# A change to a kernel

A Trainium2 kernel in raw Bass. Each change is traced through the code before it is run; then its result is given, and at the end why.

## The inputs

From the reference program:

~~~python
kernel_name = 'mk_decoder_preln_d1_seqx_r8_5eba38'
~~~

The reference program's inputs, by name, type and shape:

~~~text
x: float32 [2, 256, 512]
ctx_4096: float32 [2, 512, 512]
L0_attn_norm_w: float32 [512]
L0_attn_in_proj_w: float32 [18560, 512]
L0_attn_conv_w: float32 [10240, 4]
L0_attn_conv_b: float32 [10240]
L0_attn_dt_bias: float32 [128]
L0_attn_A_log: float32 [128]
L0_attn_Dp: float32 [128]
L0_attn_gnorm_w: float32 [8192]
L0_attn_out_proj_w: float32 [512, 8192]
L0_xattn_x1_scale: float32 [1]
L0_xattn_x1_zp: float32 [1]
L0_xattn_x2_scale: float32 [1]
L0_xattn_x2_zp: float32 [1]
L0_ffn_W: float32 [512, 512]
L0_ffn_b: float32 [512]
L0_ffn_A: float32 [512, 32]
L0_ffn_Bmat: float32 [32, 512]
L0_ffn_LiMEs: float32 [8, 32]
~~~

## The kernel

This version passes the check below. Parts that the changes do not touch are left out, as marked.

~~~python
import concourse.bass as bass
from concourse import mybir
from contextlib import ExitStack
D = 512
B, S = 2, 256
T = B * S
P = 128
TT = T // P
KT = D // P
HEADS, HD, GROUPS = 128, 64, 8
INNER = HEADS * HD
PAIRS = INNER // P
PPG = PAIRS // GROUPS
TAPS = 4
W_IN = 2 * KT * P
W_ALL = W_IN + D
N_PAR = 8
W_ROW = W_ALL + N_PAR
BC_W = 2 * KT * P
BC_ROW = BC_W + 2 * (TAPS + 1)
CTX = 512
EXPERTS, RANK = 8, 32
GATE = RANK + EXPERTS
MJ = S + P
EPS, EPS_RMS, EPS_G = 1e-5, 1e-5, 1e-5
CENTRE = 128.0
ROUND = 1.5 * 2.0 ** 23
OUT_SCALE = 16.0 / RANK
WARM_UP = 40
def late(count):
    return not isinstance(count, int) or count > 0
def build(nc, x_d, ctx_d, wdt_d, dtpar_d, normw_d, wmain_d, wbc_d, quant_d, wffn_d, ffnb_d,
          gate_d, bmat_d, limes_d, limest_d, out_d):
    f32, f32r, bf16 = mybir.dt.float32, mybir.dt.float32r, mybir.dt.bfloat16
    ALU, ACT, AX = mybir.AluOpType, mybir.ActivationFunctionType, mybir.AxisListType
    ds = bass.ds
    with ExitStack() as ctx:
        def sb(name, shape, dt=f32):
            return ctx.enter_context(nc.sbuf_tensor(name, shape, dt))
        def sem(name):
            return ctx.enter_context(nc.semaphore(name))
        cs_dram = nc.dram_tensor("cs_rows", [HEADS, T], f32).ap()
# ... lines 43 to 46 left out
        cs_tok = sb("cs_tok", [P, TT, HEADS])
        w_raw = sb("w_raw", [P, 4, W_ROW])
        win_hi = sb("win_hi", [P, 2, W_IN], f32r)
        win_lo = sb("win_lo", [P, 2, W_IN], f32r)
        wout_hi = sb("wout_hi", [P, 4, D], f32r)
        wout_lo = sb("wout_lo", [P, 4, D], f32r)
        bc_raw = sb("bc_raw", [P, BC_ROW])
        wbc_hi = sb("wbc_hi", [P, BC_W], f32r)
        wbc_lo = sb("wbc_lo", [P, BC_W], f32r)
        csb = sb("csb", [P, 4, 2, T])
        decay = sb("decay", [P, 2, B, 2, MJ])
        cs_own = sb("cs_own", [P, 2, TT, 2])
        cbm = sb("cbm", [P, B, MJ])
        conv = sb("conv", [P, T])
        conv_bc = sb("conv_bc", [P, T])
        hidT = sb("hidT", [P, 2, T])
        gate = sb("gate", [P, 2, T])
        bcT = sb("bcT", [P, 2, T])
        hid_dt = sb("hid_dt", [P, 2, TT, P])
# ... lines 66 to 95 left out
        lnr = sb("lnr", [P, 2, TT])
        biasb = sb("biasb", [P, D])
        odd = sb("odd", [P, 1])
        limes = sb("limes", [EXPERTS, RANK])
        limesT = sb("limesT", [RANK, EXPERTS])
        ffn_small = sb("ffn_small", [P, 9, TT, EXPERTS])
        ffn_one = sb("ffn_one", [P, 8, TT])
        normed = decay[:].rearrange("p r b h m -> p (r b h m)")[:, 0:TT * D].rearrange("p (t d) -> p t d", t=TT)
        hnorm = w_raw[:, 2:4].rearrange("p r w -> p (r w)")[:, 0:TT * D].rearrange("p (t d) -> p t d", t=TT)
        wdt = csb[:, 0].rearrange("p h t -> p (h t)")[:, 0:KT * P]
        residual = (yg[:, 0, :], yg[:, 1, :], sq[:, 0, :], sq[:, 1, :])
        wdt_hi, wdt_lo = y_hi[:, 0, :], y_lo[:, 0, :]
        dtT, csT = csb[:, 1, 0, :], csb[:, 1, 1, :]
        tmpA, tmpB, tmpC, onesT = csb[:, 2, 0, :], csb[:, 2, 1, :], csb[:, 3, 0, :], csb[:, 3, 1, :]
        qscaled = csb[:].rearrange("p r h t -> p (r h t)")[:, 0:TT * D].rearrange("p (t d) -> p t d", t=TT)
        ctxsum = csb[:].rearrange("p r h t -> p (r h t)")[:, TT * D:(TT + B) * D].rearrange("p (b d) -> p b d", b=B)
        qT = hidT[:].rearrange("p r t -> p (r t)").bitcast(bf16).rearrange("p (t d) -> p t d", t=TT)
        qround = gate[:].rearrange("p r t -> p (r t)").bitcast(bf16).rearrange("p (t d) -> p t d", t=TT)
        identb = sb("identb", [P, P], bf16)
        xT_hi, xT_lo = wout_hi, wout_lo
        zh = v[0:GATE, :]
        zp = conv[0:RANK, :]
        wT = conv_bc[0:EXPERTS, :]
        bmat = sqacc[0:RANK, :]
        zst = y_hi[0:3 * RANK, 0, :]
        bst = y_lo[0:3 * RANK, 0, :]
        def ctxq(n):
            return ctx_raw[:, n - 1, :].bitcast(bf16)[:, 0:D] if n else ctx_first[:]
        def wffn(k, lower):
            if k < 2:
                return (wbc_lo if lower else wbc_hi)[:, k * D:(k + 1) * D]
            return (wffn_lo if lower else wffn_hi)[:, (k - 2) * D:(k - 1) * D]
        ps_out = ctx.enter_context(nc.psum_tensor("ps_out", [P, TT, D], f32))
        ps_h = ctx.enter_context(nc.psum_tensor("ps_h", [P, T], f32))
        ps_z = ctx.enter_context(nc.psum_tensor("ps_z", [P, T], f32))
        ps_y = ctx.enter_context(nc.psum_tensor("ps_y", [P, T], f32))
        ps_t = ctx.enter_context(nc.psum_tensor("ps_t", [P, T], f32))
        work = (ps_h, ps_z, ps_y, ps_t)
        x_in = [sem(f"x_in{t}") for t in range(TT)]
        wdt_in, pre_in, qpar_in, ctx_in = sem("wdt_in"), sem("pre_in"), sem("qpar_in"), sem("ctx_in")
        cs_out = sem("cs_out")
        w_in = [sem(f"w_in{i}") for i in range(4)]
        csb_in = [sem(f"csb_in{i}") for i in range(4)]
        bc_in, ffn_in, bmat_in, stored = sem("bc_in"), sem("ffn_in"), sem("bmat_in"), sem("stored")
        pre_dve, pre_act, pre_pool, pre_pe = sem("pre_dve"), sem("pre_act"), sem("pre_pool"), sem("pre_pe")
        pe_hid, pe_gate, pe_bc, pe_cb = sem("pe_hid"), sem("pe_gate"), sem("pe_bc"), sem("pe_cb")
        pe_tr, pe_y, pe_out, pe_ss = sem("pe_tr"), sem("pe_y"), sem("pe_out"), sem("pe_ss")
        act_tap, act_hid, act_gate = sem("act_tap"), sem("act_hid"), sem("act_gate")
        act_tapbc, act_bc, act_exp = sem("act_tapbc"), sem("act_bc"), sem("act_exp")
        act_yhi, act_sq = sem("act_yhi"), sem("act_sq")
        dve_conv, dve_convbc, dve_hiddt = sem("dve_conv"), sem("dve_convbc"), sem("dve_hiddt")
        low_win, low_wout, low_wbc, dve_cb = sem("low_win"), sem("low_wout"), sem("low_wbc"), sem("dve_cb")
        dve_m, dve_v, dve_yg, dve_ylo = sem("dve_m"), sem("dve_v"), sem("dve_yg"), sem("dve_ylo")
        dve_ms, dve_acc, dve_sub = sem("dve_ms"), sem("dve_acc"), sem("dve_sub")
        pool_win, pool_wout, pool_wbc = sem("pool_win"), sem("pool_wout"), sem("pool_wbc")
        pool_own, pool_sq, pool_rstd = sem("pool_own"), sem("pool_sq"), sem("pool_rstd")
        act_ctx, dve_ctx, dve_half = sem("act_ctx"), sem("dve_ctx"), sem("dve_half")
        c_mm, c_sum, r_sum, r_add = sem("c_mm"), sem("c_sum"), sem("r_sum"), sem("r_add")
        bst_done, bstlo_done, gate_split, gate_low = sem("bst_done"), sem("bstlo_done"), sem("gate_split"), sem("gate_low")
        ln_step, ln_var, ln_root, ln_out = sem("ln_step"), sem("ln_var"), sem("ln_root"), sem("ln_out")
        q_scaled, q_step, q_round = sem("q_scaled"), sem("q_step"), sem("q_round")
        q_tr, q_copy, x_shift = sem("q_tr"), sem("q_copy"), sem("x_shift")
        x_mm, x_add, n_tr, n_hi, n_lo = sem("x_mm"), sem("x_add"), sem("n_tr"), sem("n_hi"), sem("n_lo")
        g_mm, g_copy, bias_add = sem("g_mm"), sem("g_copy"), sem("bias_add")
        mix_dve, mix_act, mix_pool, mix_pe = sem("mix_dve"), sem("mix_act"), sem("mix_pool"), sem("mix_pe")
        d_mm, y_done, h_turned = sem("d_mm"), sem("y_done"), sem("h_turned")
        def slots(eng, slot):
            for k in range(PPG):
                slot(eng, k, 0, k, True, False)
            with eng.Fori(1, GROUPS - 1) as g:
                for k in range(PPG):
                    slot(eng, PPG * g + k, g, k, False, False)
            for k in range(PPG):
                slot(eng, PPG * (GROUPS - 1) + k, GROUPS - 1, k, False, True)
        block = ctx.enter_context(nc.Block())
        @block.sync
        def _(eng):
            for t in range(TT):
                eng.dma_start(acc[:, t, :], x_d[t // 2, (t % 2) * P:(t % 2 + 1) * P, :]).then_inc(x_in[t], 16)
            eng.dma_start(wdt, wdt_d).then_inc(wdt_in, 16)
            eng.dma_start(normw[:], normw_d).then_inc(pre_in, 16)
            eng.dma_start(dtpar[:], dtpar_d).then_inc(pre_in, 16)
            eng.dma_start(bc_raw[:], wbc_d[0]).then_inc(bc_in, 16)
            eng.dma_start(w_raw[:, 0, :], wmain_d[0]).then_inc(w_in[0], 16)
            eng.dma_start(w_raw[:, 1, :], wmain_d[1]).then_inc(w_in[1], 16)
            eng.dma_start(qpar[:], quant_d.rearrange("a n -> (a n)").partition_broadcast(P)).then_inc(qpar_in, 16)
            eng.dma_start(ctx_raw[:], ctx_d.rearrange("b (k p) d -> p (b k) d", p=P)).then_inc(ctx_in, 16)
            eng.dma_start(biasb[:], ffnb_d.rearrange("a n -> (a n)").partition_broadcast(P)).then_inc(ffn_in, 16)
            eng.dma_start(gate_raw[:], gate_d).then_inc(ffn_in, 16)
            eng.dma_start(limes[:], limes_d).then_inc(ffn_in, 16)
            eng.dma_start(limesT[:], limest_d).then_inc(ffn_in, 16)
            eng.wait_ge(pre_dve, DVE_CS)
            eng.dma_start(cs_dram, csT).then_inc(cs_out, 16)
            eng.wait_ge(cs_out, 16)
            def slot(eng, s, g, k, first, last):
                r = k % 4
                if not (first and k < 2):
                    if late(s - 3):
                        eng.wait_ge(dve_ylo, s - 3)
                    eng.dma_start(w_raw[:, r, :], wmain_d[s]).then_inc(w_in[r], 16)
                if first and k == 1:
                    eng.wait_ge(pre_pe, PE_TOK)
                if late(s - 3):
                    eng.wait_ge(dve_sub, 8 * s - 24)
                eng.dma_start(csb[:, r].rearrange("p h t -> p (h t)"),
                              cs_dram[ds(2 * s, 2), :].rearrange("h t -> (h t)").partition_broadcast(P)
                              ).then_inc(csb_in[r], 16)
                if k == 1:
                    eng.wait_ge(act_bc, 2 * g + 2)
                    if last:
                        eng.dma_start(bc_raw[:, 0:BC_W], wffn_d[:, 0:2 * D]).then_inc(bc_in, 16)
                    else:
                        eng.dma_start(bc_raw[:], wbc_d[g + 1]).then_inc(bc_in, 16)
                if last and k == 6:
                    eng.wait_ge(low_wbc, GROUPS + 1)
                    eng.dma_start(bc_raw[:, 0:BC_W], wffn_d[:, 2 * D:]).then_inc(bc_in, 16)
# ... lines 212 to 219 left out
        def _(eng):
# ... lines 221 to 236 left out
            eng.tensor_tensor(rstd[:], ms[:], half_neg[:], ALU.pow).then_inc(pre_pool, 1)
            def split_in(r4, r2):
                eng.tensor_scalar(win_hi[:, r2, :], w_raw[:, r4, 0:W_IN], 1.0, 0.0, ALU.mult,
                                  ALU.add).then_inc(pool_win, 1)
            def split_out(r4):
                eng.tensor_scalar(wout_hi[:, r4, :], w_raw[:, r4, W_IN:W_ALL], 1.0, 0.0,
                                  ALU.mult, ALU.add).then_inc(pool_wout, 1)
            def lower_in(r4, r2, n):
                eng.wait_ge(pool_win, n)
                eng.tensor_tensor(win_lo[:, r2, :], w_raw[:, r4, 0:W_IN], win_hi[:, r2, :].bitcast(f32),
                                  ALU.subtract).then_inc(low_win, 1)
            def lower_out(r4, n):
                eng.wait_ge(pool_wout, n)
                eng.tensor_tensor(wout_lo[:, r4, :], w_raw[:, r4, W_IN:W_ALL], wout_hi[:, r4, :].bitcast(f32),
                                  ALU.subtract).then_inc(low_wout, 1)
            def lower_bc(n):
                eng.wait_ge(pool_wbc, n)
                eng.tensor_tensor(wbc_lo[:], bc_raw[:, 0:BC_W], wbc_hi[:].bitcast(f32),
                                  ALU.subtract).then_inc(low_wbc, 1)
            eng.wait_ge(bc_in, 16)
            eng.tensor_scalar(wbc_hi[:], bc_raw[:, 0:BC_W], 1.0, 0.0, ALU.mult, ALU.add).then_inc(pool_wbc, 1)
# ... lines 258 to 263 left out
            for t in range(TT):
                eng.wait_ge(pre_dve, DVE_HT + t + 1)
                eng.tensor_tensor(acc[:, t, :], acc[:, t, :], residual[t], ALU.add).then_inc(pre_pool, 1)
            eng.wait_ge(pre_act, ACT_TOK)
            def own_sums(s, r2):
                eng.tensor_copy(cs_own[:, r2], cs_tok[:, :, ds(2 * s, 2)]).then_inc(pool_own, 1)
            own_sums(0, 0)
            def slot(eng, s, g, k, first, last):
# ... lines 272 to 275 left out
                    if first and 0 < k < 3:
                        eng.wait_ge(pe_gate, s)
                    if late(s - 2):
                        eng.wait_ge(pe_out, s - 2)
                if k == 4:
                    eng.wait_ge(bc_in, 16 * (g + 2))
                    eng.wait_ge(pe_bc, 2 * g + 2)
                if not (last and k == PPG - 1):
                    if late(s):
                        eng.wait_ge(dve_sub, 8 * s)
                    own_sums(s + 1, 1 - r2)
                if not (last and k == PPG - 1):
                    split_in(n4, (k + 1) % 2)
                    split_out(n4)
                    lower_in(n4, (k + 1) % 2, s + 2)
                    lower_out(n4, s + 2)
                if k == 4:
                    eng.tensor_scalar(wbc_hi[:], bc_raw[:, 0:BC_W], 1.0, 0.0, ALU.mult, ALU.add).then_inc(pool_wbc, 1)
                    lower_bc(g + 2)
                sum_squares(s, g, k, first)
                if k == 1 and not first:
                    eng.wait_ge(dve_ms, g)
                    eng.tensor_tensor(rstd[:], ms[:], half_neg[:], ALU.pow).then_inc(pool_rstd, 1)
            def sum_squares(s, g, k, first):
                if k == 1 or (first and k == 0):
                    return
                eng.wait_ge(act_sq, s)
                if k == 2:
                    if late(g):
                        eng.wait_ge(pe_ss, g)
                    eng.tensor_tensor(sqacc[:], sq[:, 0, :], sq[:, 1, :], ALU.add).then_inc(pool_sq, 1)
                else:
                    eng.wait_ge(pool_sq, (PPG - 1) * g + k - 2 if k else (PPG - 1) * (g - 1) + PPG - 2)
                    eng.tensor_tensor(sqacc[:], sqacc[:], sq[:, (k - 1) % 2, :], ALU.add).then_inc(pool_sq, 1)
            slots(eng, slot)
            eng.wait_ge(bc_in, 16 * (GROUPS + 2))
            eng.tensor_scalar(wffn_hi[:], bc_raw[:, 0:BC_W], 1.0, 0.0, ALU.mult, ALU.add).then_inc(pool_wbc, 1)
            eng.wait_ge(dve_ms, GROUPS)
            eng.tensor_tensor(rstd[:], ms[:], half_neg[:], ALU.pow).then_inc(pool_rstd, 1)
            def root(r, t):
                eng.wait_ge(ln_var, TT * r + t + 1)
                eng.tensor_tensor(lnr[:, r, t:t + 1], lnv[:, r, t:t + 1], half_neg[:, 0:1],
                                  ALU.pow).then_inc(ln_root, 1)
            def shift(t):
                eng.wait_ge(c_sum, 2)
                eng.wait_ge(r_add, t + 1)
                eng.tensor_tensor(qscaled[:, t, :], qscaled[:, t, :], ctxsum[:, t // 2, :], ALU.add).then_inc(x_shift, 1)
            def add_bias(t):
                eng.wait_ge(ffn_in, 64)
                eng.wait_ge(ln_out, TT + t + 1)
                eng.tensor_tensor(acc[:, t, :], acc[:, t, :], biasb[:], ALU.add).then_inc(bias_add, 1)
# ... lines 327 to 346 left out
        def _(eng):
            eng.wait_ge(wdt_in, 16)
            eng.activation(wdt_hi, wdt, ACT.Copy).then_inc(pre_act, 1)
            eng.wait_ge(pre_in, 32)
            for k in range(KT):
                eng.wait_ge(pre_pe, k + 1)
                eng.activation(hT_hi[:, k, :], ps_out[:, k, :], ACT.Identity, scale=normw[:, k:k + 1]).then_inc(pre_act, 1)
            eng.wait_ge(pre_dve, DVE_ABS)
            eng.activation(tmpA, tmpA, ACT.Exp, scale=-1.0).then_inc(pre_act, 1)
            eng.activation(negA[:], dtpar[:, 1:2], ACT.Exp).then_inc(pre_act, 1)
            def tap_bc(which, g, bank, out):
                base = BC_W + which * (TAPS + 1)
                eng.wait_ge(pe_bc, 2 * g + which + 1)
                if late(2 * g):
                    eng.wait_ge(act_bc, 2 * g + which)
                eng.activation(out, bank[:], ACT.Identity, bias=bc_raw[:, base + TAPS:base + TAPS + 1],
                               scale=bc_raw[:, base + TAPS - 1:base + TAPS]).then_inc(act_tapbc, 1)
            def silu_bc(which, g, src):
                eng.wait_ge(dve_convbc, 6 * g + 3 * which + 3)
                if late(2 * g):
                    eng.wait_ge(pe_cb, 2 * g)
                eng.activation(bcT[:, which, :], src, ACT.Silu).then_inc(act_bc, 1)
            def tap(s, g, k):
                r4 = k % 4
                eng.wait_ge(pe_hid, s + 1)
                eng.wait_ge(w_in[r4], 16 * (2 * g + k // 4 + 1))
                if late(s):
                    eng.wait_ge(act_hid, s)
                eng.activation(conv[:], ps_h[:], ACT.Identity, bias=w_raw[:, r4, W_ALL + 4:W_ALL + 5],
                               scale=w_raw[:, r4, W_ALL + 3:W_ALL + 4]).then_inc(act_tap, 1)
            eng.wait_ge(pre_dve, DVE_ONEP)
            eng.activation(tmpC, tmpB, ACT.Ln).then_inc(pre_act, 1)
            tap_bc(0, 0, ps_z, conv_bc[:])
            tap_bc(1, 0, ps_y, gate[:, 1, :])
            tap(0, 0, 0)
            silu_bc(0, 0, conv_bc[:])
            def slot(eng, s, g, k, first, last):
                if k == 0 and first:
                    eng.wait_ge(pre_pe, PE_TOK - 1)
                    eng.activation(dt_tok[:].rearrange("p t h -> p (t h)"), ps_out[:, 0, :], ACT.Copy).then_inc(pre_act, 1)
                    eng.wait_ge(pre_pe, PE_TOK)
                    eng.activation(cs_tok[:].rearrange("p t h -> p (t h)"), ps_out[:, 1, :], ACT.Copy).then_inc(pre_act, 1)
                    silu_bc(1, g, gate[:, 1, :])
                    hidden(s, k)
                    gates(s, k)
                    decays(s, k)
                    return
                if k == 0:
                    tap_bc(1, g, ps_z, conv_bc[:])
                    silu_bc(1, g, conv_bc[:])
                if k == PPG - 1 and not last:
                    tap_bc(0, g + 1, ps_z, conv_bc[:])
                    silu_bc(0, g + 1, conv_bc[:])
                tap(s, g, k)
                decays(s, k)
                hidden(s, k)
                gates(s, k)
                finish_y(s, g, k, first)
                if first:
                    scale_context(k - 1)
                if last and k == 4:
                    scale_context(PPG - 1)
            def decays(s, k):
                eng.wait_ge(dve_sub, 8 * s + 8)
                eng.activation(decay[:, k % 2].rearrange("p b h m -> p (b h m)"),
                               decay[:, k % 2].rearrange("p b h m -> p (b h m)"), ACT.Exp).then_inc(act_exp, 1)
            def hidden(s, k):
                eng.wait_ge(dve_conv, 3 * s + 3)
                if late(s - 1):
                    eng.wait_ge(dve_v, s - 1)
                eng.activation(hidT[:, k % 2, :], conv[:], ACT.Silu).then_inc(act_hid, 1)
            def gates(s, k):
                eng.wait_ge(pe_gate, s + 1)
                if late(s - 1):
                    eng.wait_ge(dve_yg, s - 1)
                eng.activation(gate[:, k % 2, :], ps_z[:], ACT.Silu).then_inc(act_gate, 1)
            def scale_context(k):
                if k == 0:
                    eng.wait_ge(ctx_in, 16)
                    eng.wait_ge(dve_half, 6)
                eng.activation(ctx_raw[:, k, :], ctx_raw[:, k, :], ACT.Identity, bias=qpar[:, 3:4],
                               scale=qinv[:, 1:2]).then_inc(act_ctx, 1)
            def finish_y(s, g, k, first):
                q2, q4 = (k - 1) % 2, (k - 1) % 4
                eng.wait_ge(dve_yg, s)
                if late(s - 2):
                    eng.wait_ge(pe_out, s - 2)
                eng.activation(y_hi[:, q2, :], yg[:, q2, :], ACT.Copy,
                               scale=w_raw[:, q4, W_ALL + 6:W_ALL + 7]).then_inc(act_yhi, 1)
                if not (first and k < 3):
                    gs, ks = (g, k - 3) if k >= 3 else (g - 1, k - 3 + PPG)
                    eng.wait_ge(pool_sq, (PPG - 1) * gs + max(ks, 1))
                eng.activation(sq[:, q2, :], yg[:, q2, :], ACT.Square).then_inc(act_sq, 1)
            slots(eng, slot)
            finish_y(PAIRS, GROUPS, 0, False)
            eng.wait_ge(ffn_in, 64)
            eng.activation(gate_hi[:], gate_raw[:], ACT.Copy).then_inc(gate_split, 1)
            def column_sums(b):
                eng.wait_ge(c_mm, b + 1)
                eng.wait_ge(dve_sub, 8 * PAIRS)
                eng.activation(ctxsum[:, b, :], work[2 + b][:], ACT.Identity, bias=qcon[:, 3:4],
                               scale=qcon[:, 0:1]).then_inc(c_sum, 1)
            def shifted(t):
                eng.wait_ge(x_mm, t + 1)
                eng.activation(rowsum[:, t:t + 1], ps_out[:, t, D // 2:D // 2 + 1], ACT.Copy,
                               scale=qcon[:, 1:2]).then_inc(r_sum, 1)
                eng.wait_ge(r_sum, t + 1)
                eng.wait_ge(q_round, t + 1)
                eng.activation(qscaled[:, t, :], work[t][:], ACT.Identity, bias=rowsum[:, t:t + 1]).then_inc(r_add, 1)
            def scaled(t):
                eng.wait_ge(ln_out, t + 1)
                eng.wait_ge(dve_sub, 8 * PAIRS)
                eng.activation(qscaled[:, t, :], normed[:, t, :], ACT.Identity, bias=qpar[:, 1:2],
                               scale=qinv[:, 0:1]).then_inc(q_scaled, 1)
            def q_turned(t):
                eng.wait_ge(q_tr, t + 1)
                eng.wait_ge(dve_v, PAIRS)
                eng.activation(qT[:, t, :], ps_out[:, t, :].bitcast(bf16)[:, 0:D], ACT.Copy).then_inc(q_copy, 1)
            def n_upper(t):
                eng.wait_ge(n_tr, t + 1)
                eng.activation(xT_hi[:, t, :], ps_out[:, t, :], ACT.Copy).then_inc(n_hi, 1)
            column_sums(0)
            column_sums(1)
# ... lines 470 to 483 left out
            eng.wait_ge(bmat_in, 16)
            eng.wait_ge(dve_ylo, PAIRS)
            eng.wait_ge(pe_out, PAIRS)
            eng.activation(bst[0:RANK, :], bmat, ACT.Copy).then_inc(bst_done, 1)
            eng.activation(bst[2 * RANK:3 * RANK, :], bmat, ACT.Copy).then_inc(bst_done, 1)
            def gate_copy(t):
                eng.wait_ge(g_mm, t + 1)
                eng.activation(zh[:, t * P:(t + 1) * P], ps_out[0:GATE, t, 0:P], ACT.Copy).then_inc(g_copy, 1)
            gate_copy(0)
            n_upper(2)
# ... lines 494 to 497 left out
            eng.wait_ge(mix_dve, MIX_LOGITS)
            eng.activation(ffn_small[:, 3], ffn_small[:, 2], ACT.Exp).then_inc(mix_act, 1)
            eng.wait_ge(mix_dve, MIX_THRESH)
            eng.activation(ffn_small[:, 6], ffn_small[:, 5], ACT.Exp, scale=-2.0).then_inc(mix_act, 1)
            eng.wait_ge(mix_pe, 2)
            eng.activation(wT, ps_out[0:EXPERTS, 1, :], ACT.Copy).then_inc(mix_act, 1)
# ... lines 504 to 507 left out
        def _(eng):
            n_pre = [0]
            def pre(ins):
                n_pre[0] += 1
                ins.then_inc(pre_dve, 1)
# ... lines 513 to 550 left out
            pre(eng.scalar_tensor_tensor(out=tmpA, in0=tmpB, scalar=-1.0, in1=tmpA, op0=ALU.add, op1=ALU.subtract))
            def convolve(out, src, w, done, count):
                src_b = src.rearrange("p (b t) -> p b t", b=B)
                out_b = out.rearrange("p (b t) -> p b t", b=B)
                for n, back in enumerate((1, 2, 3)):
                    if n:
                        eng.wait_ge(done, count + n)
                    eng.scalar_tensor_tensor(out=out_b[:, :, back:], in0=src_b[:, :, 0:S - back],
                                             scalar=w[:, TAPS - 1 - back:TAPS - back], in1=out_b[:, :, back:],
                                             op0=ALU.mult, op1=ALU.add).then_inc(done, 1)
            def conv_group(which, g, bank, out):
                base = BC_W + which * (TAPS + 1)
                eng.wait_ge(act_tapbc, 2 * g + which + 1)
                convolve(out, bank[:], bc_raw[:, base:base + TAPS], dve_convbc, 6 * g + 3 * which)
            eng.wait_ge(pre_act, 8)
            eng.wait_ge(pre_dve, n_pre[0])
            pre(eng.tensor_tensor(tmpC, tmpC, tmpA, ALU.subtract))
            eng.wait_ge(pre_dve, n_pre[0])
            pre(eng.scalar_tensor_tensor(out=dtT, in0=dtT, scalar=0.0, in1=tmpC, op0=ALU.max, op1=ALU.add))
            eng.wait_ge(pre_dve, n_pre[0])
            eng.wait_ge(pre_act, 7)
            pre(eng.tensor_scalar(tmpA, dtT, negA[:], -1.0, ALU.mult, ALU.mult))
            eng.wait_ge(pre_dve, n_pre[0])
# ... lines 574 to 578 left out
            def slot(eng, s, g, k, first, last):
                r2 = k % 2
                if not (first and k == 0):
                    scale_hidden(s, k)
                if k == 2 and not first:
                    add_group(g - 1)
                if k == PPG - 1 and not last:
                    conv_group(0, g + 1, ps_z, conv_bc[:])
                if k == 0:
                    conv_group(1, g, *((ps_y, gate[:, 1, :]) if first else (ps_z, conv_bc[:])))
                if first and k == 0:
                    conv_hidden(s, k)
                exponents(s, g, k)
                if k == 0:
                    if late(s):
                        eng.wait_ge(dve_m, s)
                    eng.wait_ge(pe_cb, 2 * g + 1)
                    eng.tensor_tensor(cbm[:, 1, :], (ps_y if first else ps_z)[:, 0:MJ], causal[:], ALU.mult).then_inc(dve_cb, 1)
                    eng.wait_ge(pe_cb, 2 * g + 2)
                    eng.tensor_tensor(cbm[:, 0, :], ps_t[:, 0:MJ], causal[:], ALU.mult).then_inc(dve_cb, 1)
                if not (first and k == 0):
                    conv_hidden(s, k)
                if k == 1 and not first:
                    mean_squares(g - 1)
                if first and k == 1:
                    eng.wait_ge(pre_pool, 11 + TT)
                if not (first and k == 0):
                    combine(s, k)
                eng.wait_ge(act_exp, s + 1)
                if k == 0:
                    eng.wait_ge(dve_cb, 2 * g + 2)
                eng.tensor_tensor(decay[:, r2], decay[:, r2], cbm[:].unsqueeze(2).broadcast_to([P, B, 2, MJ]),
                                  ALU.mult).then_inc(dve_m, 1)
                if not (first and k == 0):
                    lower_y(s, k)
                if first and k == 0:
                    constants()
                if first and k >= 2:
                    quantise_context(k - 2)
                if last and k in (4, 5):
                    quantise_context(k + 2)
            def conv_hidden(s, k):
                eng.wait_ge(act_tap, s + 1)
                convolve(conv[:], ps_h[:], w_raw[:, k % 4, W_ALL:W_ALL + TAPS], dve_conv, 3 * s)
            def constants():
                eng.wait_ge(qpar_in, 16)
                for n in range(2):
                    eng.reciprocal(qinv[:, n:n + 1], qpar[:, 2 * n:2 * n + 1]).then_inc(dve_half, 1)
                    eng.tensor_scalar(qcon[:, n:n + 1], qpar[:, 2 * n + 1:2 * n + 2], -1.0, CENTRE, ALU.mult,
                                      ALU.add).then_inc(dve_half, 1)
                eng.tensor_tensor(qcon[:, 2:3], qpar[:, 0:1], qpar[:, 2:3], ALU.mult).then_inc(dve_half, 1)
                eng.wait_ge(dve_half, 5)
                eng.tensor_scalar(qcon[:, 3:4], qcon[:, 0:1], qcon[:, 1:2], float(CTX), ALU.mult,
                                  ALU.mult).then_inc(dve_half, 1)
            def quantise_context(k):
                x = ctx_raw[:, k, :]
                eng.wait_ge(act_ctx, k + 1)
                eng.tensor_scalar(x, x, 0.0, 255.0, ALU.max, ALU.min).then_inc(dve_ctx, 1)
                eng.wait_ge(dve_ctx, 2 * k + 1)
                eng.tensor_scalar(ctxq(k), x, ROUND, -(ROUND + CENTRE), ALU.add, ALU.add).then_inc(dve_ctx, 1)
            def exponents(s, g, k):
                r2, r4 = k % 2, k % 4
                eng.wait_ge(csb_in[r4], 16 * (2 * g + k // 4 + 1))
                eng.wait_ge(pool_own, s + 1)
                if late(s - 1):
                    eng.wait_ge(pe_y, s - 1)
                for b in range(B):
                    for h in range(2):
                        for j, (lo, n) in enumerate(((0, S), (S, P))):
                            eng.tensor_scalar(decay[:, r2, b, h, lo:lo + n],
                                              csb[:, r4, h, (b + 1) * S - n:(b + 1) * S],
                                              cs_own[:, r2, 2 * b + j, h:h + 1], 0.0,
                                              ALU.subtract, ALU.min).then_inc(dve_sub, 1)
            def scale_hidden(s, k):
                q2 = (k - 1) % 2
                eng.wait_ge(pe_tr, s)
                if late(s - 2):
                    eng.wait_ge(pe_y, s - 2)
                own = dt_tok[:, :, ds(2 * (s - 1), 2)].unsqueeze(3).broadcast_to([P, TT, 2, HD])
                eng.tensor_tensor(hid_dt[:, q2].rearrange("p t (h c) -> p t h c", h=2),
                                  ps_t[:].rearrange("p (t h c) -> p t h c", t=TT, h=2), own,
                                  ALU.mult).then_inc(dve_hiddt, 1)
            def combine(s, k):
                q2, q4 = (k - 1) % 2, (k - 1) % 4
                eng.wait_ge(pe_y, s)
                eng.wait_ge(act_hid, s)
                if late(s - 1):
                    eng.wait_ge(dve_yg, s - 1)
                eng.scalar_tensor_tensor(out=v[:], in0=hidT[:, q2, :], scalar=w_raw[:, q4, W_ALL + 5:W_ALL + 6],
                                         in1=ps_y[:], op0=ALU.mult, op1=ALU.add).then_inc(dve_v, 1)
                eng.wait_ge(act_gate, s)
                if late(s - 2):
                    eng.wait_ge(dve_ylo, s - 2)
                eng.wait_ge(dve_v, s)
                eng.tensor_tensor(yg[:, q2, :], v[:], gate[:, q2, :], ALU.mult).then_inc(dve_yg, 1)
            def lower_y(s, k):
                q2, q4 = (k - 1) % 2, (k - 1) % 4
                eng.wait_ge(act_yhi, s)
                eng.scalar_tensor_tensor(out=y_lo[:, q2, :], in0=yg[:, q2, :],
                                         scalar=w_raw[:, q4, W_ALL + 6:W_ALL + 7],
                                         in1=y_hi[:, q2, :].bitcast(f32), op0=ALU.mult,
                                         op1=ALU.subtract).then_inc(dve_ylo, 1)
            def mean_squares(g):
                eng.wait_ge(pe_ss, g + 1)
                eng.tensor_scalar(ms[:], ps_t[:, 0:TT], 1.0 / (INNER // GROUPS), EPS_G, ALU.mult,
                                  ALU.add).then_inc(dve_ms, 1)
            def add_group(g):
                eng.wait_ge(pool_rstd, g + 1)
                eng.wait_ge(pe_out, PPG * (g + 1))
                for t in range(TT):
                    add_tile(t)
            def add_tile(t):
                eng.scalar_tensor_tensor(out=acc[:, t, :], in0=ps_out[:, t, :], scalar=rstd[:, t:t + 1],
                                         in1=acc[:, t, :], op0=ALU.mult, op1=ALU.add).then_inc(dve_acc, 1)
            slots(eng, slot)
            scale_hidden(PAIRS, 0)
# ... lines 695 to 704 left out
            def variance(r, t):
                eng.bn_stats(stats[:, t, :], acc[:, t, :]).then_inc(ln_step, 1)
                eng.wait_ge(ln_step, 2 * (TT * r + t) + 1)
                eng.bn_aggr(mv[:, t, :], stats[:, t, :]).then_inc(ln_step, 1)
                eng.wait_ge(ln_step, 2 * (TT * r + t) + 2)
                eng.tensor_scalar(lnv[:, r, t:t + 1], mv[:, t, 1:2], EPS, None, ALU.add).then_inc(ln_var, 1)
            def norm(r, t):
                eng.wait_ge(ln_root, TT * r + t + 1)
                if r:
                    eng.wait_ge(q_scaled, t + 1)
                eng.tensor_scalar(normed[:, t, :], acc[:, t, :], mv[:, t, 0:1], lnr[:, r, t:t + 1],
                                  ALU.subtract, ALU.mult).then_inc(ln_out, 1)
            def last_group(t):
                add_tile(t)
                eng.wait_ge(dve_acc, TT * (GROUPS - 1) + t + 1)
                variance(0, t)
            def quantise(t):
                eng.wait_ge(q_scaled, t + 1)
                eng.tensor_scalar(qscaled[:, t, :], qscaled[:, t, :], 0.0, 255.0, ALU.max, ALU.min).then_inc(q_step, 1)
                eng.wait_ge(q_step, t + 1)
                eng.tensor_scalar(qround[:, t, :], qscaled[:, t, :], ROUND, -(ROUND + CENTRE), ALU.add,
                                  ALU.add).then_inc(q_round, 1)
            def cross(t):
                eng.wait_ge(x_shift, t + 1)
                eng.scalar_tensor_tensor(out=acc[:, t, :], in0=qscaled[:, t, :], scalar=qcon[:, 2:3],
                                         in1=acc[:, t, :], op0=ALU.mult, op1=ALU.add).then_inc(x_add, 1)
                eng.wait_ge(x_add, t + 1)
                variance(1, t)
            def n_lower(t):
                eng.wait_ge(n_hi, t + 1)
                eng.tensor_tensor(xT_lo[:, t, :], ps_out[:, t, :], xT_hi[:, t, :].bitcast(f32),
                                  ALU.subtract).then_inc(n_lo, 1)
# ... lines 737 to 763 left out
            def mix(ins):
                n_mix[0] += 1
                ins.then_inc(mix_dve, 1)
            def settle():
                eng.wait_ge(mix_dve, n_mix[0])
# ... lines 769 to 837 left out
        def _(eng):
            mm = nc.tensor.matmul
            def tr(out, src, n=P):
                return nc.tensor.transpose(out, src, ident[:n, :n])
            def keep_up(bank, n):
                for _ in range(n):
                    mm(bank[:, 0:P], identb[:], identb[:], start=True, stop=True)
# ... lines 845 to 852 left out
            def project(out, w_hi, w_lo, done):
                n = 0
                for w, h in ((w_hi, hT_hi), (w_hi, hT_lo), (w_lo, hT_hi)):
                    for k in range(KT):
                        last = mm(out, w[:, k * P:(k + 1) * P], h[:, k, :], start=n == 0, stop=n == 3 * KT - 1)
                        n += 1
                last.then_inc(done, 1)
# ... lines 860 to 871 left out
            def start_up():
                project(ps_y[:], wbc_hi[:, KT * P:], wbc_lo[:, KT * P:], pe_bc)
                eng.wait_ge(pre_dve, DVE_CS)
                for n, src in enumerate((dtT, csT)):
                    for t in range(TT):
                        last = tr(ps_out[:, n, t * P:(t + 1) * P], src[:, t * P:(t + 1) * P])
                    last.then_inc(pre_pe, 1)
                eng.wait_ge(dve_convbc, 3)
                project(ps_z[:], win_hi[:, 0, KT * P:], win_lo[:, 0, KT * P:], pe_gate)
            def slot(eng, s, g, k, first, last):
# ... lines 882 to 892 left out
                if k == 0:
# ... lines 894 to 896 left out
                    for b, bank in ((1, ps_y if first else ps_z), (0, ps_t)):
                        q = b * S
                        mm(bank[:, 0:S], bcT[:, 0, q:q + P], bcT[:, 1, q:q + S], start=True, stop=True)
                        mm(bank[:, S:MJ], bcT[:, 0, q + P:q + S], bcT[:, 1, q + P:q + S], start=True,
                           stop=True).then_inc(pe_cb, 1)
                if k == 1 and not first:
                    sum_channels(g - 1)
# ... lines 904 to 915 left out
                if k == 1 and not first:
                    eng.wait_ge(dve_ms, g)
                for t in range(TT):
                    done = tr(ps_t[:, t * P:(t + 1) * P], hidT[:, r2, t * P:(t + 1) * P])
# ... lines 920 to 923 left out
                    eng.wait_ge(act_gate, s + 1)
                    project(ps_z[:], wbc_hi[:, which * KT * P:(which + 1) * KT * P],
                            wbc_lo[:, which * KT * P:(which + 1) * KT * P], pe_bc)
            def scan_heads(s, k):
                q2 = (k - 1) % 2
                eng.wait_ge(dve_hiddt, s)
                eng.wait_ge(dve_m, s)
                if late(s - 1):
                    eng.wait_ge(dve_v, s - 1)
                for h in range(2):
                    for b in range(B):
                        out = ps_y[h * HD:(h + 1) * HD, b * S:(b + 1) * S]
                        mm(out, hid_dt[:, q2, 2 * b, h * HD:(h + 1) * HD], decay[:, q2, b, h, 0:S],
                           start=True, stop=False)
                        done = mm(out[:, P:S], hid_dt[:, q2, 2 * b + 1, h * HD:(h + 1) * HD],
                                  decay[:, q2, b, h, S:MJ], start=False, stop=True)
                done.then_inc(pe_y, 1)
            def project_out(s, g, k):
                pair, q2, q4 = (k - 2) % PPG, (k - 2) % 2, (k - 2) % 4
                eng.wait_ge(dve_ylo, s - 1)
                for t in range(TT):
                    if k == 2 and late(TT * g):
                        eng.wait_ge(dve_acc, TT * (g - 1) + t + 1)
                    for n, (y, w) in enumerate(((y_hi, wout_hi), (y_hi, wout_lo), (y_lo, wout_hi))):
                        done = mm(ps_out[:, t, :], y[:, q2, t * P:(t + 1) * P], w[:, q4, :],
                                  start=pair == 0 and n == 0, stop=pair == PPG - 1 and n == 2)
                done.then_inc(pe_out, 1)
            def sum_channels(g):
                eng.wait_ge(pool_sq, (PPG - 1) * (g + 1))
                for t in range(TT):
                    done = mm(ps_t[:, t:t + 1], sqacc[:, t * P:(t + 1) * P], ones[:], start=True, stop=True)
                done.then_inc(pe_ss, 1)
            slots(eng, slot)
            scan_heads(PAIRS, 0)
            project_out(PAIRS, GROUPS, 0)
            eng.wait_ge(pool_sq, (PPG - 1) * GROUPS - 1)
            eng.wait_ge(dve_hiddt, PAIRS)
            for t in range(TT):
                mm(ps_t[:, t:t + 1], sqacc[:, t * P:(t + 1) * P], ones[:], start=True, stop=True)
            eng.wait_ge(low_wout, PAIRS)
            project_out(PAIRS + 1, GROUPS, 1)
            eng.wait_ge(act_sq, PAIRS)
            for t in range(TT):
                done = mm(ps_t[:, TT + t:TT + t + 1], sq[:, (PAIRS - 1) % 2, t * P:(t + 1) * P], ones[:],
                          start=True, stop=True)
            done.then_inc(pe_ss, 1)
            eng.wait_ge(dve_ctx, 2 * PPG)
            eng.wait_ge(dve_v, PAIRS)
            eng.wait_ge(dve_ms, GROUPS)
            for b in range(B):
                for k in range(KT):
                    done = mm(work[2 + b][:], onesb[:], ctxq(b * KT + k), start=k == 0, stop=k == KT - 1)
                done.then_inc(c_mm, 1)
            def products(out, lower, upper, t, passes=(0, 1, 2)):
                for n in passes:
                    x, part = ((xT_hi, upper), (xT_hi, lower), (xT_lo, upper))[n]
                    for k in range(KT):
                        mm(out, x[:, t, k * P:(k + 1) * P], part(k), start=n == 0 and k == 0,
                           stop=n == 2 and k == KT - 1)
            def turn_rounded(t):
                eng.wait_ge(q_round, t + 1)
                eng.wait_ge(dve_acc, TT * (GROUPS - 1) + t + 1)
                bank = ps_out[:, t, :].bitcast(bf16)
                for k in range(KT):
                    done = nc.tensor.transpose(bank[:, k * P:(k + 1) * P], qround[:, t, k * P:(k + 1) * P], identb[:])
                done.then_inc(q_tr, 1)
            def cross(t):
                eng.wait_ge(q_copy, t + 1)
                for k in range(KT):
                    turned = qT[:, t, k * P:(k + 1) * P]
                    mm(work[t][:], turned, ctxq(t // 2 * KT + k), start=k == 0, stop=k == KT - 1)
                    done = mm(ps_out[:, t, D // 2:D // 2 + 1], turned, onesb[:, 0:1], start=k == 0, stop=k == KT - 1)
                done.then_inc(x_mm, 1)
            def turn_normed(t):
                eng.wait_ge(ln_out, TT + t + 1)
                for k in range(KT):
                    done = tr(ps_out[:, t, k * P:(k + 1) * P], normed[:, t, k * P:(k + 1) * P])
                done.then_inc(n_tr, 1)
            def gate_columns(t):
                eng.wait_ge(n_lo, t + 1)
                eng.wait_ge(gate_low, 1)
                n = 0
                for w, x in ((gate_hi, xT_hi), (gate_hi, xT_lo), (gate_lo, xT_hi)):
                    for k in range(KT):
                        done = mm(ps_out[0:GATE, t, 0:P], w[:, k, :], x[:, t, k * P:(k + 1) * P], start=n == 0,
                                  stop=n == 3 * KT - 1)
                        n += 1
                done.then_inc(g_mm, 1)
            def ffn(t, passes=(0, 1, 2)):
                eng.wait_ge(x_add, t + 1)
                eng.wait_ge(low_wbc, GROUPS + 2)
                products(work[t][:], lambda k: wffn(k, True), lambda k: wffn(k, False), t, passes)
# ... lines 1016 to 1063 left out
DVE_VAR = 2 * TT + 2
DVE_H = DVE_VAR + 1 + TT
DVE_HT = DVE_H + KT
DVE_R = DVE_HT + TT + 1
DVE_V = DVE_R + 1
DVE_ABS = DVE_V + 1
DVE_ONEP = DVE_ABS + 1
DVE_CS = DVE_ONEP + 4 + B
PE_DT = KT + 1
PE_TOK = PE_DT + 2
ACT_TOK = KT + 6
MIX_ABS = 7
MIX_LOGITS = MIX_ABS + 7
MIX_THRESH = MIX_LOGITS + 3 + TT + 1
MIX_WT = MIX_THRESH + 7
MIX_ZP = MIX_WT + 1
# ... lines 1080 to 1082 left out
    def by_width(w):
        return w.T.reshape(KT, P, -1).transpose(1, 0, 2)
# ... lines 1085 to 1105 left out
        for n, rows in enumerate((rows_b, rows_c)):
# ... lines 1107 to 1123 left out
def kernel(**inputs):
# ... lines 1125 to 1130 left out
    for name, a in lay_out(inputs).items():
        a = np.ascontiguousarray(a)
        arrays[f"in_{name}"] = a
        args.append(nc.dram_tensor(f"in_{name}", a.shape, mb.dt.from_np(a.dtype), kind="ExternalInput").ap())
    args.append(nc.dram_tensor("out_x", (B, S, D), mb.dt.float32, kind="ExternalOutput").ap())
# ... lines 1136 to 1139 left out
~~~

## The check

Each version is built for the chip and then run in the instruction-level simulator with its race detector on. The run must end, and the outputs must be finite and agree with the reference within bounds. A version can fail by a data race, a semaphore race, a deadlock, NaN or inf, wrong values, a read of memory that it has not written, or a refusal by the build. The simulator fills memory that was never written with NaN and refuses most reads of bytes that still belong to an earlier tile.

## Change 1, to the kernel above

~~~diff
--- before.py
+++ after.py
@@ -146,7 +146,7 @@
         dve_conv, dve_convbc, dve_hiddt = sem("dve_conv"), sem("dve_convbc"), sem("dve_hiddt")
         low_win, low_wout, low_wbc, dve_cb = sem("low_win"), sem("low_wout"), sem("low_wbc"), sem("dve_cb")
         dve_m, dve_v, dve_yg, dve_ylo = sem("dve_m"), sem("dve_v"), sem("dve_yg"), sem("dve_ylo")
-        dve_ms, dve_acc, dve_sub = sem("dve_ms"), sem("dve_acc"), sem("dve_sub")
+        dve_ms, dve_acc = sem("dve_ms"), sem("dve_acc")
         pool_win, pool_wout, pool_wbc = sem("pool_win"), sem("pool_wout"), sem("pool_wbc")
         pool_own, pool_sq, pool_rstd = sem("pool_own"), sem("pool_sq"), sem("pool_rstd")
         act_ctx, dve_ctx, dve_half = sem("act_ctx"), sem("dve_ctx"), sem("dve_half")
@@ -196,7 +196,7 @@
                 if first and k == 1:
                     eng.wait_ge(pre_pe, PE_TOK)
                 if late(s - 3):
-                    eng.wait_ge(dve_sub, 8 * s - 24)
+                    eng.wait_ge(act_exp, s - 3)
                 eng.dma_start(csb[:, r].rearrange("p h t -> p (h t)"),
                               cs_dram[ds(2 * s, 2), :].rearrange("h t -> (h t)").partition_broadcast(P)
                               ).then_inc(csb_in[r], 16)
@@ -282,7 +282,7 @@
                     eng.wait_ge(pe_bc, 2 * g + 2)
                 if not (last and k == PPG - 1):
                     if late(s):
-                        eng.wait_ge(dve_sub, 8 * s)
+                        eng.wait_ge(act_exp, s)
                     own_sums(s + 1, 1 - r2)
                 if not (last and k == PPG - 1):
                     split_in(n4, (k + 1) % 2)
@@ -385,11 +385,13 @@
                     eng.wait_ge(pre_pe, PE_TOK - 1)
                     eng.activation(dt_tok[:].rearrange("p t h -> p (t h)"), ps_out[:, 0, :], ACT.Copy).then_inc(pre_act, 1)
                     eng.wait_ge(pre_pe, PE_TOK)
-                    eng.activation(cs_tok[:].rearrange("p t h -> p (t h)"), ps_out[:, 1, :], ACT.Copy).then_inc(pre_act, 1)
+                    eng.activation(cs_tok[:].rearrange("p t h -> p (t h)"), ps_out[:, 1, :], ACT.Copy,
+                                   scale=-1.0).then_inc(pre_act, 1)
                     silu_bc(1, g, gate[:, 1, :])
                     hidden(s, k)
                     gates(s, k)
-                    decays(s, k)
+                    decays(s, g, k)
+                    decays(s + 1, g, k + 1)
                     return
                 if k == 0:
                     tap_bc(1, g, ps_z, conv_bc[:])
@@ -398,18 +400,28 @@
                     tap_bc(0, g + 1, ps_z, conv_bc[:])
                     silu_bc(0, g + 1, conv_bc[:])
                 tap(s, g, k)
-                decays(s, k)
                 hidden(s, k)
                 gates(s, k)
                 finish_y(s, g, k, first)
+                if not (last and k == PPG - 1):
+                    decays(s + 1, g + (k + 1) // PPG, (k + 1) % PPG)
                 if first:
                     scale_context(k - 1)
                 if last and k == 4:
                     scale_context(PPG - 1)
-            def decays(s, k):
-                eng.wait_ge(dve_sub, 8 * s + 8)
-                eng.activation(decay[:, k % 2].rearrange("p b h m -> p (b h m)"),
-                               decay[:, k % 2].rearrange("p b h m -> p (b h m)"), ACT.Exp).then_inc(act_exp, 1)
+            def decays(s, g, k):
+                r2, r4 = k % 2, k % 4
+                eng.wait_ge(csb_in[r4], 16 * (2 * g + k // 4 + 1))
+                eng.wait_ge(pool_own, s + 1)
+                if late(s - 1):
+                    eng.wait_ge(pe_y, s - 1)
+                for b in range(B):
+                    for h in range(2):
+                        for j, (lo, n) in enumerate(((0, S), (S, P))):
+                            done = eng.activation(decay[:, r2, b, h, lo:lo + n],
+                                                  csb[:, r4, h, (b + 1) * S - n:(b + 1) * S], ACT.Exp,
+                                                  bias=cs_own[:, r2, 2 * b + j, h:h + 1])
+                done.then_inc(act_exp, 1)
             def hidden(s, k):
                 eng.wait_ge(dve_conv, 3 * s + 3)
                 if late(s - 1):
@@ -443,7 +455,7 @@
             eng.activation(gate_hi[:], gate_raw[:], ACT.Copy).then_inc(gate_split, 1)
             def column_sums(b):
                 eng.wait_ge(c_mm, b + 1)
-                eng.wait_ge(dve_sub, 8 * PAIRS)
+                eng.wait_ge(act_exp, PAIRS)
                 eng.activation(ctxsum[:, b, :], work[2 + b][:], ACT.Identity, bias=qcon[:, 3:4],
                                scale=qcon[:, 0:1]).then_inc(c_sum, 1)
             def shifted(t):
@@ -455,7 +467,7 @@
                 eng.activation(qscaled[:, t, :], work[t][:], ACT.Identity, bias=rowsum[:, t:t + 1]).then_inc(r_add, 1)
             def scaled(t):
                 eng.wait_ge(ln_out, t + 1)
-                eng.wait_ge(dve_sub, 8 * PAIRS)
+                eng.wait_ge(act_exp, PAIRS)
                 eng.activation(qscaled[:, t, :], normed[:, t, :], ACT.Identity, bias=qpar[:, 1:2],
                                scale=qinv[:, 0:1]).then_inc(q_scaled, 1)
             def q_turned(t):
@@ -588,7 +600,6 @@
                     conv_group(1, g, *((ps_y, gate[:, 1, :]) if first else (ps_z, conv_bc[:])))
                 if first and k == 0:
                     conv_hidden(s, k)
-                exponents(s, g, k)
                 if k == 0:
                     if late(s):
                         eng.wait_ge(dve_m, s)
@@ -607,8 +618,11 @@
                 eng.wait_ge(act_exp, s + 1)
                 if k == 0:
                     eng.wait_ge(dve_cb, 2 * g + 2)
-                eng.tensor_tensor(decay[:, r2], decay[:, r2], cbm[:].unsqueeze(2).broadcast_to([P, B, 2, MJ]),
-                                  ALU.mult).then_inc(dve_m, 1)
+                for b in range(B):
+                    done = eng.scalar_tensor_tensor(out=decay[:, r2, b], in0=decay[:, r2, b], scalar=1.0,
+                                                    in1=cbm[:, b].unsqueeze(1).broadcast_to([P, 2, MJ]),
+                                                    op0=ALU.min, op1=ALU.mult)
+                done.then_inc(dve_m, 1)
                 if not (first and k == 0):
                     lower_y(s, k)
                 if first and k == 0:
@@ -636,19 +650,6 @@
                 eng.tensor_scalar(x, x, 0.0, 255.0, ALU.max, ALU.min).then_inc(dve_ctx, 1)
                 eng.wait_ge(dve_ctx, 2 * k + 1)
                 eng.tensor_scalar(ctxq(k), x, ROUND, -(ROUND + CENTRE), ALU.add, ALU.add).then_inc(dve_ctx, 1)
-            def exponents(s, g, k):
-                r2, r4 = k % 2, k % 4
-                eng.wait_ge(csb_in[r4], 16 * (2 * g + k // 4 + 1))
-                eng.wait_ge(pool_own, s + 1)
-                if late(s - 1):
-                    eng.wait_ge(pe_y, s - 1)
-                for b in range(B):
-                    for h in range(2):
-                        for j, (lo, n) in enumerate(((0, S), (S, P))):
-                            eng.tensor_scalar(decay[:, r2, b, h, lo:lo + n],
-                                              csb[:, r4, h, (b + 1) * S - n:(b + 1) * S],
-                                              cs_own[:, r2, 2 * b + j, h:h + 1], 0.0,
-                                              ALU.subtract, ALU.min).then_inc(dve_sub, 1)
             def scale_hidden(s, k):
                 q2 = (k - 1) % 2
                 eng.wait_ge(pe_tr, s)
@@ -930,13 +931,12 @@
                 eng.wait_ge(dve_m, s)
                 if late(s - 1):
                     eng.wait_ge(dve_v, s - 1)
-                for h in range(2):
-                    for b in range(B):
-                        out = ps_y[h * HD:(h + 1) * HD, b * S:(b + 1) * S]
-                        mm(out, hid_dt[:, q2, 2 * b, h * HD:(h + 1) * HD], decay[:, q2, b, h, 0:S],
-                           start=True, stop=False)
-                        done = mm(out[:, P:S], hid_dt[:, q2, 2 * b + 1, h * HD:(h + 1) * HD],
-                                  decay[:, q2, b, h, S:MJ], start=False, stop=True)
+                for b in range(B):
+                    for src, lo, n in ((2 * b, 0, S), (2 * b + 1, S, P)):
+                        for h in range(2):
+                            done = mm(ps_y[h * HD:(h + 1) * HD, (b + 1) * S - n:(b + 1) * S],
+                                      hid_dt[:, q2, src, h * HD:(h + 1) * HD], decay[:, q2, b, h, lo:lo + n],
+                                      start=lo == 0, stop=lo > 0)
                 done.then_inc(pe_y, 1)
             def project_out(s, g, k):
                 pair, q2, q4 = (k - 2) % PPG, (k - 2) % 2, (k - 2) % 4
~~~

### Trace

1. Hunks in order.
 - The semaphore `dve_sub` is removed.
 - Sync reuses `csb[:, r]` after `act_exp >= s - 3`.
 - Pool overwrites `cs_own[:, 1 - r2]` after `act_exp >= s`.
 - ACT writes `cs_tok` with `scale=-1.0`. Slot 0 calls `decays` for pairs 0 and 1, and later slots call it for `s + 1` after `finish_y`.
 - `decays` is now eight Exp activations from `csb` with bias `cs_own`, and one `act_exp` increment.
 - `column_sums` and `scaled` wait `act_exp >= PAIRS`.
 - DVE loses `exponents`. The multiply becomes two `scalar_tensor_tensor` with `ALU.min` at 1.0, then `ALU.mult`.
 - PE reorders the matmuls of `scan_heads` in the one-bank `ps_y`.

2. Arithmetic. The old value is exp(min(csb - own, 0)) · cbm. The new value is min(exp(csb + (-own)), 1) · cbm, because `cs_tok` holds the negated sums and `own_sums` copies them. Exp is monotone, so the two agree. The slices `(b + 1) * S - n:(b + 1) * S` and `2 * b + j` are the same as before. `cs_own` is read in the printed lines only as this bias. Any reader of `cs_tok` in lines left out is not visible.

3. Can the unclamped Exp overflow? For an own token later than column m the exponent is positive, over at most 127 steps in a block. A sum above about 88.7 gives +inf in fp32. `scalar=1.0 ... op0=ALU.min` then makes it 1.0 before the multiply by the causal zero, so 0·inf never forms. An inf can therefore stand in `decay` between ACT and DVE, depending on the drawn dt and A, which are not printed. The stated check asks for finite outputs. This stays open as a risk: it fails only if the simulator objects to an inf that is then clamped.

4. Legality of the new operands. `cs_own[:, r2, 2 * b + j, h:h + 1]` is [128, 1] in SBUF, a legal per-partition bias; the Trainium skill's ScalarE page gives func(scale · in + bias). Input and output are [128, 256] or [128, 128]. On DVE, `decay[:, r2, b]` is [128, 2, 384] and `cbm[:, b].unsqueeze(1).broadcast_to([P, 2, MJ])` matches. All start at partition 0, so the two-quadrant hang does not arise.

5. `decay` overwritten too early? `decays(s)` waits `pe_y >= s - 1`. `scan_heads(s)` handles pair s-1 and raises `pe_y` to s, so the wait covers pairs through s-2, the last user of half `r2`. That scan waited `dve_m`, so the DVE multiply is covered too. For s = 0 and 1 the area aliases `normed`. Its printed PE transposes feed `pre_pe`, which ACT waited for through KT, and ACT also waited for `DVE_ONEP`, later in DVE's count than `DVE_HT + TT`. No hazard appears.

6. `csb` and `cs_own` reuse. Sync at s = 4 waits `act_exp >= 1`: pair 0 has been read, the slot's former tenant. At s = 63 it waits 60, so pair 59 is read. Pool in slot s writes `cs_own` for s+1, over pair s-1's sums; `act_exp >= s` means pairs 0 to s-1 are finished.

7. Does one increment on the eighth activation cover the seven before it? All are on ACT, whose queue the Trainium skill calls strict FIFO (page "TensorE: Matmul & The Clock Gate"). The eight outputs are disjoint, and none reads another's result, so no same-engine read-after-write arises. That earlier writes have landed when the eighth completes is not stated in so many words; in-order service makes it the natural reading. The same holds for the two DVE multiplies before `dve_m`. This leaves a smaller residual risk.

8. Waits lost with `exponents` on DVE: `csb_in`, `pool_own`, `pe_y >= s - 1`. DVE no longer reads `csb` or `cs_own`. The `decay` write follows `act_exp >= s + 1`, which ACT raises only after the same three waits. `scale_hidden` has its own `pe_y >= s - 2`, and `combine` its own `pe_y >= s`. `conv_hidden` reads `w_raw` after `act_tap`, which follows ACT's `w_in`. Nothing is left uncovered in printed lines.

9. Cycles, first trips. ACT slot 0 runs `decays(0)`, needing `csb_in[0]` 16 and `pool_own` 1; Pool issues `own_sums(0)` after `ACT_TOK` = 10, the `cs_tok` copy just before. `decays(1)` needs `csb_in[1]` 16 and `pool_own` 2. Sync sends `csb[:, 1]` after `PE_TOK`, already reached by ACT, and before its `act_bc` wait. Pool slot 0 issues `own_sums(1)` with no `act_exp` wait, since `late(0)` is false. Lines 272-275 are partly unseen.

10. Middle trip, s = 20 (g = 2, k = 4). ACT calls `decays(21, 2, 5)`: `csb_in[1]` at 16·(4+1+1) = 96, `pool_own` 22, `pe_y` 20. `csb_in[1]` serves pairs 1, 5, 9, 13, 17, 21, the sixth being 96. Sync's load for 21 needs `act_exp` 18, long past. Pool's `own_sums(21)` needs `act_exp` 20, raised in ACT slot 18, and `bc_in` 64 and `pe_bc` 6, which belong to slots before or at the group's start. `pe_y` 20 is already implied by `finish_y` waiting `dve_yg` 20. DVE slot 20 waits `act_exp` 21, raised in ACT slot 19. DVE's `combine` precedes that wait, so `finish_y` can proceed.

11. Group edge and end. At k = 7, `g + (k + 1) // PPG` gives g+1 and k = 0, with threshold 16·(2(g+1)+1), right for the reload. At slot 62, `decays(63, 7, 7)` waits `csb_in[3]` 256; sync's slot 62 first waits `low_wbc >= 9`, which Pool raises in slot 60 by `lower_bc(9)`. Slot 63 issues no decay, so `act_exp` ends at 64 = `PAIRS`, and `column_sums` and `scaled` pass. `qscaled` then overlays `csb` after ACT's own finished reads.

12. PSUM flags in `scan_heads`. For b = 0: h = 0 starts partitions 0-63, columns 0-255; h = 1 starts 64-127; then the two 128-column accumulations to columns 128-255. The Trainium skill's PSUM page limits a start to the quadrants written, so h = 1's start leaves quadrants 0-1 alone. The b = 1 starts clear bits of columns already finished. Each accumulation finds its bits set by its own h. Matmuls complete in program order, so the increment on the last covers all eight.

13. Leftover `dve_sub` names: every printed use (sync, Pool, ACT `decays`, `column_sums`, `scaled`, DVE) is altered. A use in left-out lines cannot be judged.

14. Weighing. No printed line gives a certain fault. The riskiest new access is ACT's write of `decay[:, r2, b, h, lo:lo + n]` one slot ahead, closed by `eng.wait_ge(pe_y, s - 1)`. The main doubt is an infinite Exp on masked entries, neutralised by `ALU.min`; the smaller one is the single increment per eight activations. The forecast is a pass, with NaN or inf on the way as the next candidate.

Verdict before the run: it passes the check (chance of passing: 62 in 100).

### Result

The version produced NaN or inf.

~~~text
NonfiniteError: dt.float32@csb_set:[[4096, 128], [1, 256]]_acted has 8127 nonfinite elements, 24.8016357421875%
~~~

## Trying a fix

Step 3 names the fault: the Exp that reads `csb` overflows before the DVE clamp. The 8127 nonfinite elements, 24.8% of 128 by 256, are all but one of the 8128 entries below the diagonal. The clamp has to precede Exp; an ACT Relu supplies it.

~~~diff
--- before.py
+++ after.py
@@ -147,5 +147,5 @@
         low_win, low_wout, low_wbc, dve_cb = sem("low_win"), sem("low_wout"), sem("low_wbc"), sem("dve_cb")
         dve_m, dve_v, dve_yg, dve_ylo = sem("dve_m"), sem("dve_v"), sem("dve_yg"), sem("dve_ylo")
-        dve_ms, dve_acc = sem("dve_ms"), sem("dve_acc")
+        dve_ms, dve_acc, act_sub = sem("dve_ms"), sem("dve_acc"), sem("act_sub")
         pool_win, pool_wout, pool_wbc = sem("pool_win"), sem("pool_wout"), sem("pool_wbc")
         pool_own, pool_sq, pool_rstd = sem("pool_own"), sem("pool_sq"), sem("pool_rstd")
@@ -386,6 +386,5 @@
                     eng.activation(dt_tok[:].rearrange("p t h -> p (t h)"), ps_out[:, 0, :], ACT.Copy).then_inc(pre_act, 1)
                     eng.wait_ge(pre_pe, PE_TOK)
-                    eng.activation(cs_tok[:].rearrange("p t h -> p (t h)"), ps_out[:, 1, :], ACT.Copy,
-                                   scale=-1.0).then_inc(pre_act, 1)
+                    eng.activation(cs_tok[:].rearrange("p t h -> p (t h)"), ps_out[:, 1, :], ACT.Copy).then_inc(pre_act, 1)
                     silu_bc(1, g, gate[:, 1, :])
                     hidden(s, k)
@@ -419,8 +418,11 @@
                     for h in range(2):
                         for j, (lo, n) in enumerate(((0, S), (S, P))):
-                            done = eng.activation(decay[:, r2, b, h, lo:lo + n],
-                                                  csb[:, r4, h, (b + 1) * S - n:(b + 1) * S], ACT.Exp,
-                                                  bias=cs_own[:, r2, 2 * b + j, h:h + 1])
-                done.then_inc(act_exp, 1)
+                            eng.activation(decay[:, r2, b, h, lo:lo + n],
+                                           csb[:, r4, h, (b + 1) * S - n:(b + 1) * S], ACT.Relu,
+                                           bias=cs_own[:, r2, 2 * b + j, h:h + 1],
+                                           scale=-1.0).then_inc(act_sub, 1)
+                eng.wait_ge(act_sub, 8 * s + 8)
+                eng.activation(decay[:, r2].rearrange("p b h m -> p (b h m)"),
+                               decay[:, r2].rearrange("p b h m -> p (b h m)"), ACT.Exp, scale=-1.0).then_inc(act_exp, 1)
             def hidden(s, k):
                 eng.wait_ge(dve_conv, 3 * s + 3)
@@ -619,9 +621,6 @@
                 if k == 0:
                     eng.wait_ge(dve_cb, 2 * g + 2)
-                for b in range(B):
-                    done = eng.scalar_tensor_tensor(out=decay[:, r2, b], in0=decay[:, r2, b], scalar=1.0,
-                                                    in1=cbm[:, b].unsqueeze(1).broadcast_to([P, 2, MJ]),
-                                                    op0=ALU.min, op1=ALU.mult)
-                done.then_inc(dve_m, 1)
+                eng.tensor_tensor(decay[:, r2], decay[:, r2], cbm[:].unsqueeze(2).broadcast_to([P, B, 2, MJ]),
+                                  ALU.mult).then_inc(dve_m, 1)
                 if not (first and k == 0):
                     lower_y(s, k)
~~~

Relu gives max(own - csb, 0), so `scale=-1.0` makes Exp compute exp(min(csb - own, 0)), at most 1. The late `ALU.min` becomes needless. ACT waits for its eight Relu increments per pair, 8 * s + 8, before Exp reads `decay`; `act_exp` then also covers the reads of `csb` and `cs_own`. One semaphore replaces the removed `dve_sub`. The remaining risk is a fault that the overflow hid, in the earlier ACT schedule or the reordered `scan_heads`; a pass is likelier. Chance of passing: 80 in 100.

The patched version passed the check.

The pass confirms that bounding the argument before `ACT.Exp` cures the overflow, though the patched version was not run on a chip. The patch gives up the fused subtract and Exp: eight Relus, a wait on `act_sub` and one Exp take its place. The subtraction stays on ACT, and the clamp moves there from DVE. The return to one DVE multiply was not tested alone, and a single increment after two DVE multiplies is now untried.

## Why change 1 failed

The deciding rule is the stated check, which fails a version by "NaN or inf": an inf written by ACT fails there, whatever DVE makes of it later. Before the change, `ALU.subtract, ALU.min` with 0.0 kept every argument of Exp at or below zero, masked entries included.

On a chip (not run) the clamp at 1.0 and the mask would likely give the right values, so only the checker objects. The ScalarE page gives +Inf→+Inf for exp and says that exp overflows far positive.

The trace in hindsight. Step 3 found the place but weighed it too lightly. It left the inf in `decay` open as a risk and cited from the check only that "The stated check asks for finite outputs". The check also lists "NaN or inf" as a failure in its own right. Step 14 therefore called the doubt "neutralised", though it named NaN or inf on the way as the next candidate. A smaller slip is in step 5: it says that the printed PE transposes of `normed` feed `pre_pe`, but the only printed ones, in `turn_normed`, raise `n_tr`. Step 10 puts `bc_in` 64 before or at the group's start, but sync issues that load at `k == 1` of group 2, in slot 17, which is still ahead of Pool's slot 20.

The removed clamp line was the evidence. Step 2 treated the clamp before and the clamp after Exp as equal, which holds for final values but not for the intermediate. The input magnitudes are not printed, so overflow was possible rather than certain from the page.

The recounted semaphore values in steps 9 to 11 agree with the code: `ACT_TOK` 10, `csb_in[1]` 96, `csb_in[3]` 256, `act_exp` 64.

To carry over. When a change moves a clamp from before an Exp to after it, check the range of the unclamped argument over masked entries too, because this check rejects an inf on the way even if a later min removes it.
